# DLRM tower: six picked tables with three-deep one-hot buffers, layer work moved among the transposes, chunk-by-chunk last layer 1, and a reordered layer 2

A Trainium2 kernel in raw Bass, reviewed for correctness before it was run.

## The reference

~~~python
import numpy as np
import jax
import jax.numpy as jnp
def _softmax(x, axis=-1):
    return jax.nn.softmax(x, axis=axis)
def _gelu(x):
    return jax.nn.gelu(x, approximate=True)
def _silu(x):
    return jax.nn.silu(x)
def _sigmoid(x):
    return jax.nn.sigmoid(x)
def _layernorm(x, axis=-1, eps=1e-05):
    m = jnp.mean(x, axis=axis, keepdims=True)
    v = jnp.var(x, axis=axis, keepdims=True)
    return (x - m) / jnp.sqrt(v + eps)
def _scatter_add(tgt, idx, src, axis=0):
    return tgt.at[idx].add(src)
def _segment_sum(src, seg, n):
    return jax.ops.segment_sum(src, seg, n)
kernel_name = 'mk_dlrm_tower_d1_rec_r8_4334e6'
def setup_inputs(seed: int=0):
    np.random.seed(seed)
    _w = jnp.asarray
    def _rec_inputs():
        import jax
        import jax.numpy as jnp
        _tk = jax.random.key(seed)
        dense_ctx = jax.random.normal(jax.random.fold_in(_tk, 190), (512, 16), jnp.float32)
        ids = jnp.stack([jax.random.randint(jax.random.fold_in(_tk, 200 + f), (512,), 0, v, jnp.int32) for f, v in enumerate([125000, 12500, 12500, 1250, 12500, 1000, 12500, 1250, 1250, 12500, 1000, 12500, 1000, 1250, 12500, 1250, 1250, 1250, 1250, 12500, 1250, 1250, 1250, 1000, 1000, 1000, 1250])], axis=1)
        tbl_0 = 0.05 * jax.random.normal(jax.random.fold_in(_tk, 500 + 0), (125000, 128), jnp.float32)
        tbl_1 = 0.05 * jax.random.normal(jax.random.fold_in(_tk, 500 + 1), (12500, 128), jnp.float32)
        tbl_2 = 0.05 * jax.random.normal(jax.random.fold_in(_tk, 500 + 2), (12500, 128), jnp.float32)
        tbl_3 = 0.05 * jax.random.normal(jax.random.fold_in(_tk, 500 + 3), (1250, 128), jnp.float32)
        tbl_4 = 0.05 * jax.random.normal(jax.random.fold_in(_tk, 500 + 4), (12500, 128), jnp.float32)
        tbl_5 = 0.05 * jax.random.normal(jax.random.fold_in(_tk, 500 + 5), (1000, 128), jnp.float32)
        tbl_6 = 0.05 * jax.random.normal(jax.random.fold_in(_tk, 500 + 6), (12500, 128), jnp.float32)
        tbl_7 = 0.05 * jax.random.normal(jax.random.fold_in(_tk, 500 + 7), (1250, 128), jnp.float32)
        tbl_8 = 0.05 * jax.random.normal(jax.random.fold_in(_tk, 500 + 8), (1250, 128), jnp.float32)
        tbl_9 = 0.05 * jax.random.normal(jax.random.fold_in(_tk, 500 + 9), (12500, 128), jnp.float32)
        tbl_10 = 0.05 * jax.random.normal(jax.random.fold_in(_tk, 500 + 10), (1000, 128), jnp.float32)
        tbl_11 = 0.05 * jax.random.normal(jax.random.fold_in(_tk, 500 + 11), (12500, 128), jnp.float32)
        tbl_12 = 0.05 * jax.random.normal(jax.random.fold_in(_tk, 500 + 12), (1000, 128), jnp.float32)
        tbl_13 = 0.05 * jax.random.normal(jax.random.fold_in(_tk, 500 + 13), (1250, 128), jnp.float32)
        tbl_14 = 0.05 * jax.random.normal(jax.random.fold_in(_tk, 500 + 14), (12500, 128), jnp.float32)
        tbl_15 = 0.05 * jax.random.normal(jax.random.fold_in(_tk, 500 + 15), (1250, 128), jnp.float32)
        tbl_16 = 0.05 * jax.random.normal(jax.random.fold_in(_tk, 500 + 16), (1250, 128), jnp.float32)
        tbl_17 = 0.05 * jax.random.normal(jax.random.fold_in(_tk, 500 + 17), (1250, 128), jnp.float32)
        tbl_18 = 0.05 * jax.random.normal(jax.random.fold_in(_tk, 500 + 18), (1250, 128), jnp.float32)
        tbl_19 = 0.05 * jax.random.normal(jax.random.fold_in(_tk, 500 + 19), (12500, 128), jnp.float32)
        tbl_20 = 0.05 * jax.random.normal(jax.random.fold_in(_tk, 500 + 20), (1250, 128), jnp.float32)
        tbl_21 = 0.05 * jax.random.normal(jax.random.fold_in(_tk, 500 + 21), (1250, 128), jnp.float32)
        tbl_22 = 0.05 * jax.random.normal(jax.random.fold_in(_tk, 500 + 22), (1250, 128), jnp.float32)
        tbl_23 = 0.05 * jax.random.normal(jax.random.fold_in(_tk, 500 + 23), (1000, 128), jnp.float32)
        tbl_24 = 0.05 * jax.random.normal(jax.random.fold_in(_tk, 500 + 24), (1000, 128), jnp.float32)
        tbl_25 = 0.05 * jax.random.normal(jax.random.fold_in(_tk, 500 + 25), (1000, 128), jnp.float32)
        tbl_26 = 0.05 * jax.random.normal(jax.random.fold_in(_tk, 500 + 26), (1250, 128), jnp.float32)
        _rk = jax.random.fold_in(_tk, 7)
        W_top1 = 0.0521996 * jax.random.normal(jax.random.fold_in(_tk, 801), (367, 512), jnp.float32)
        W_top2 = 0.0441942 * jax.random.normal(jax.random.fold_in(_tk, 802), (512, 256), jnp.float32)
        W_top3 = 0.0625 * jax.random.normal(jax.random.fold_in(_tk, 803), (256, 1), jnp.float32)
        b_top1 = jnp.zeros((512,), jnp.float32)
        b_top2 = jnp.zeros((256,), jnp.float32)
        return (dense_ctx, ids, tbl_0, tbl_1, tbl_2, tbl_3, tbl_4, tbl_5, tbl_6, tbl_7, tbl_8, tbl_9, tbl_10, tbl_11, tbl_12, tbl_13, tbl_14, tbl_15, tbl_16, tbl_17, tbl_18, tbl_19, tbl_20, tbl_21, tbl_22, tbl_23, tbl_24, tbl_25, tbl_26, W_top1, b_top1, W_top2, b_top2, W_top3)
    dense_ctx, ids, tbl_0, tbl_1, tbl_2, tbl_3, tbl_4, tbl_5, tbl_6, tbl_7, tbl_8, tbl_9, tbl_10, tbl_11, tbl_12, tbl_13, tbl_14, tbl_15, tbl_16, tbl_17, tbl_18, tbl_19, tbl_20, tbl_21, tbl_22, tbl_23, tbl_24, tbl_25, tbl_26, W_top1, b_top1, W_top2, b_top2, W_top3 = _rec_inputs()
    def _L0_rec_setup():
        import jax, jax.numpy as jnp
        import numpy as np
        NUM_FEATURES = 27
        EMBED_DIM = 128
        BATCH = 4096
        key = jax.random.key(seed)
        inputs = jax.random.normal(key, (BATCH, NUM_FEATURES, EMBED_DIM), dtype=jnp.float32)
        return {'inputs': inputs}
    _L0_rec_all = _L0_rec_setup()
    _L0_rec_in = {k: v for k, v in _L0_rec_all.items() if k in ()}
    del _L0_rec_all
    return {'dense_ctx': dense_ctx, 'ids': ids, 'tbl_0': tbl_0, 'tbl_1': tbl_1, 'tbl_2': tbl_2, 'tbl_3': tbl_3, 'tbl_4': tbl_4, 'tbl_5': tbl_5, 'tbl_6': tbl_6, 'tbl_7': tbl_7, 'tbl_8': tbl_8, 'tbl_9': tbl_9, 'tbl_10': tbl_10, 'tbl_11': tbl_11, 'tbl_12': tbl_12, 'tbl_13': tbl_13, 'tbl_14': tbl_14, 'tbl_15': tbl_15, 'tbl_16': tbl_16, 'tbl_17': tbl_17, 'tbl_18': tbl_18, 'tbl_19': tbl_19, 'tbl_20': tbl_20, 'tbl_21': tbl_21, 'tbl_22': tbl_22, 'tbl_23': tbl_23, 'tbl_24': tbl_24, 'tbl_25': tbl_25, 'tbl_26': tbl_26, 'W_top1': W_top1, 'b_top1': b_top1, 'W_top2': W_top2, 'b_top2': b_top2, 'W_top3': W_top3}
def reference(dense_ctx, ids, tbl_0, tbl_1, tbl_2, tbl_3, tbl_4, tbl_5, tbl_6, tbl_7, tbl_8, tbl_9, tbl_10, tbl_11, tbl_12, tbl_13, tbl_14, tbl_15, tbl_16, tbl_17, tbl_18, tbl_19, tbl_20, tbl_21, tbl_22, tbl_23, tbl_24, tbl_25, tbl_26, W_top1, b_top1, W_top2, b_top2, W_top3):
    import jax
    import jax.numpy as jnp
    def _L0_rec_ref(inputs):
        import jax, jax.numpy as jnp
        import numpy as np
        NUM_FEATURES = 27
        EMBED_DIM = 128
        BATCH = 4096
        interactions = jnp.einsum('bnd,bmd->bnm', inputs, inputs)
        n = inputs.shape[1]
        i, j = jnp.triu_indices(n, k=1)
        return interactions[:, i, j]
    e = jnp.stack([tbl_0[ids[:, 0]], tbl_1[ids[:, 1]], tbl_2[ids[:, 2]], tbl_3[ids[:, 3]], tbl_4[ids[:, 4]], tbl_5[ids[:, 5]], tbl_6[ids[:, 6]], tbl_7[ids[:, 7]], tbl_8[ids[:, 8]], tbl_9[ids[:, 9]], tbl_10[ids[:, 10]], tbl_11[ids[:, 11]], tbl_12[ids[:, 12]], tbl_13[ids[:, 13]], tbl_14[ids[:, 14]], tbl_15[ids[:, 15]], tbl_16[ids[:, 16]], tbl_17[ids[:, 17]], tbl_18[ids[:, 18]], tbl_19[ids[:, 19]], tbl_20[ids[:, 20]], tbl_21[ids[:, 21]], tbl_22[ids[:, 22]], tbl_23[ids[:, 23]], tbl_24[ids[:, 24]], tbl_25[ids[:, 25]], tbl_26[ids[:, 26]]], axis=1)
    z = _L0_rec_ref(e)
    z = z.reshape(z.shape[0], -1)
    h = jnp.concatenate([z, dense_ctx], axis=1)
    h = jnp.maximum(h @ W_top1 + b_top1, 0.0)
    h = jnp.maximum(h @ W_top2 + b_top2, 0.0)
    y = h @ W_top3
    return y
_drawn_inputs = setup_inputs
def setup_inputs(seed=0):
    import zlib
    import numpy as np
    out = dict(_drawn_inputs(seed))
    spreads = {'b_top1': (0.0, 0.1), 'b_top2': (0.0, 0.1)}
    factors = {}
    for name, (base, spread) in spreads.items():
        noise = np.random.default_rng([zlib.crc32(name.encode()), seed]).standard_normal(out[name].shape)
        drawn = base * np.exp(spread * noise) if base else spread * noise
        out[name] = jnp.asarray(drawn.astype(out[name].dtype))
    for name, factor in factors.items():
        out[name] = (out[name] * factor).astype(out[name].dtype)
    return out
~~~

## The kernel before

This version passed the check below.

~~~python
import concourse.bass as bass
from concourse import mybir
from contextlib import ExitStack
def dlrm_tower(nc, dense_rows, ids, picked_ids, gathered_tables, picked_tables,
               w1_chunks, b1_cols, w2, b2_cols, w3_cols, out):
    fp32 = mybir.dt.float32
    bf16 = mybir.dt.bfloat16
    fp16 = mybir.dt.float16
    i32 = mybir.dt.int32
    ALU = mybir.AluOpType
    ACT = mybir.ActivationFunctionType
    P = 128
    B, FG = ids.shape
    FP = picked_ids.shape[0]
    F = FG + FP
    D = gathered_tables[0].shape[1]
    T = B // P
    S = 4
    G = P // S
    Q = 32
    QUADS = [list(range(f, min(f + 4, FG))) for f in range(0, FG, 4)]
    NQ = len(QUADS)
    GB = 4
    GU = 2 * GB
    U = G // GU
    J = F - 1
    W = (J - TAIL) // 2
    DN = dense_rows.shape[0]
    BLOCK_ROWS = [W * W, W * W, W * W, J * TAIL]
    ROWS = BLOCK_ROWS[:3] + [BLOCK_ROWS[3] + DN]
    NC = len(ROWS)
    N1 = w2.shape[0] // P
    N2 = w2.shape[1] // P
    V = 125
    CH = [t.shape[0] // V for t in picked_tables]
    CM = max(CH)
    ctx = ExitStack()
    with ctx:
        def sb(name, shape, dt=fp32):
            return ctx.enter_context(nc.sbuf_tensor(name, shape, dt))
        def pb(name, shape, dt=fp32):
            return ctx.enter_context(nc.psum_tensor(name, shape, dt))
        def sem(name):
            return ctx.enter_context(nc.semaphore(name))
        ids_sb = sb("ids_sb", [P, T, FG], i32)
        pick_ids = sb("pick_ids", [V, FP, B], i32)
        pick_half = sb("pick_half", [V, 2, B], fp16)
        row_int = sb("row_int", [V, 2, CM], i32)
        row_no = sb("row_no", [V, 2, CM])
        table = sb("table", [V, 2, CM, D])
        parts = sb("parts", [V, 2, 3, CM, D], bf16)
        hot = sb("hot", [V, 2, CM, B], bf16)
        ident = sb("ident", [P, P])
        rows = sb("rows", [P, 2, FG, D])
        ET = sb("ET", [P, T, G, S, Q])
        gram = sb("gram", [P, 2, J, G])
        zT = sb("zT", [P, T, NC, P])
        w1_sb = sb("w1_sb", [P, NC, N1 * P])
        w2_sb = sb("w2_sb", [P, N1, N2 * P])
        w3_sb = sb("w3_sb", [P, N2])
        b1_sb = sb("b1_sb", [P, N1])
        b2_sb = sb("b2_sb", [P, N2])
        h1 = sb("h1", [P, N1, P])
        h2 = sb("h2", [P, N2, P])
        y_sb = sb("y_sb", [1, B])
        psT = pb("psT", [P, 2, 4, P])
        psG = pb("psG", [P, 2, 2, 512])
        psH = pb("psH", [P, 2, 4, P])
        psY = psH[0:1, 0, 3, :]
        psP = psG[:, :, 0, :]
        blocks = nc.dram_tensor("pair_blocks", (T, 2, P, W * G), fp32, kind="Internal").ap()
        tail = nc.dram_tensor("pair_tail", (T, P, TAIL * G), fp32, kind="Internal").ap()
        ids_in = sem("ids_in")
        ident_zero = sem("ident_zero")
        ident_ready = sem("ident_ready")
        pad_zero = sem("pad_zero")
        w1_in = sem("w1_in")
        w2_in = sem("w2_in")
        small_in = sem("small_in")
        dense_in = sem("dense_in")
        gathered = [[sem(f"gathered_{t}_{q}") for q in range(NQ)] for t in range(T)]
        pick_ids_in = [sem(f"pick_ids_in_{k}") for k in range(FP)]
        row_int_ready = sem("row_int_ready")
        row_no_ready = sem("row_no_ready")
        table_in = [sem(f"table_in_{k}") for k in range(FP)]
        half_ready = sem("half_ready")
        hot_ready = sem("hot_ready")
        high_ready = sem("high_ready")
        rest_ready = sem("rest_ready")
        middle_ready = sem("middle_ready")
        low_ready = sem("low_ready")
        filled = sem("filled")
        picked = sem("picked")
        picked_out = sem("picked_out")
        et_dve = sem("et_dve")
        et_act = sem("et_act")
        multiplied = sem("multiplied")
        gram_dve = sem("gram_dve")
        gram_act = sem("gram_act")
        blocks_out = [sem(f"blocks_out_{t}") for t in range(T)]
        tail_out = [sem(f"tail_out_{t}") for t in range(T)]
        blocks_in = [sem(f"blocks_in_{t}") for t in range(T)]
        tail_in = [sem(f"tail_in_{t}") for t in range(T)]
        l1_done = sem("l1_done")
        l2_done = sem("l2_done")
        l3_done = sem("l3_done")
        h1_dve = sem("h1_dve")
        h1_act = sem("h1_act")
        h2_dve = sem("h2_dve")
        h2_act = sem("h2_act")
        y_ready = sem("y_ready")
        out_done = sem("out_done")
        BY_DVE = [n >= NQ and n % 2 == 0 for n in range(T * NQ)]
        def wait_copied(eng, n):
            if sum(BY_DVE[:n]):
                eng.wait_ge(et_dve, sum(BY_DVE[:n]))
            if n - sum(BY_DVE[:n]):
                eng.wait_ge(et_act, n - sum(BY_DVE[:n]))
        def quad_views(n):
            fs = QUADS[n % NQ]
            return (ET[:, n // NQ, :, :, fs[0]:fs[-1] + 1],
                    psT[:, n % 2, 0:len(fs), :].rearrange("d f (s g) -> d g s f", s=S))
        def unit_views(m, s):
            t, u = divmod(m, U)
            src = psG[Q * s:Q * (s + 1), m % 2, :, 0:GB * S * J].rearrange(
                "i b (g c) -> i b g c", c=S * J)[:, :, :, J * s:J * (s + 1)]
            dst = gram[Q * s:Q * (s + 1), t % 2, :, GU * u:GU * (u + 1)].rearrange("i j (b g) -> i b g j", g=GB)
            return dst, src
        block = ctx.enter_context(nc.Block())
        @block.sync
        def _(sp):
            sp.dma_start(ids_sb[:, :, :], ids.rearrange("(t p) f -> p t f", p=P)).then_inc(ids_in, 16)
            for k in range(FP):
                if k >= 2:
                    sp.wait_ge(low_ready, k - 1)
                sp.dma_start(table[:, k % 2, 0:CH[k], :],
                             picked_tables[k].rearrange("(p c) d -> p c d", c=CH[k])).then_inc(table_in[k], 16)
            sp.dma_start(w1_sb[:, :, :], w1_chunks).then_inc(w1_in, 16)
            sp.dma_start(zT[BLOCK_ROWS[3]:ROWS[3], :, 3, :],
                         dense_rows.rearrange("k (t p) -> k t p", p=P)).then_inc(dense_in, 16)
            sp.dma_start(w2_sb[:, :, :], w2.rearrange("(k p) n -> p k n", p=P)).then_inc(w2_in, 16)
            sp.dma_start(b1_sb[:, :], b1_cols).then_inc(small_in, 16)
            sp.dma_start(b2_sb[:, :], b2_cols).then_inc(small_in, 16)
            sp.dma_start(w3_sb[:, :], w3_cols).then_inc(small_in, 16)
            def read_rows(t, c, block, i0, ni, w, landed):
                src = block.rearrange("(s i) (j g) -> s i j g", s=S, g=G)[:, i0:i0 + ni, :, :].rearrange(
                    "s i j g -> (i j) s g")
                sp.dma_start(zT[0:ni * w, t, c, :].rearrange("r (s g) -> r s g", s=S), src).then_inc(landed, 16)
            for t in range(T):
                sp.wait_ge(gram_dve, U * (t + 1))
                sp.wait_ge(gram_act, U * (t + 1))
                sp.dma_start(blocks[t].rearrange("b p c -> p b c"),
                             gram[:, t % 2, 0:2 * W, :].rearrange("p (b j) g -> p b (j g)", b=2)
                             ).then_inc(blocks_out[t], 16)
                sp.dma_start(tail[t], gram[:, t % 2, 2 * W:J, :].rearrange("p j g -> p (j g)")
                             ).then_inc(tail_out[t], 16)
                sp.wait_ge(blocks_out[t], 16)
                read_rows(t, 0, blocks[t, 0], 0, W, W, blocks_in[t])
                read_rows(t, 1, blocks[t, 1], 0, W, W, blocks_in[t])
                read_rows(t, 2, blocks[t, 1], W, W, W, blocks_in[t])
                sp.wait_ge(tail_out[t], 16)
                read_rows(t, 3, tail[t], 0, J, TAIL, tail_in[t])
            sp.wait_ge(y_ready, T)
            sp.dma_start(out.rearrange("b o -> o b"), y_sb[:, :]).then_inc(out_done, 16)
            sp.wait_ge(out_done, 16)
        @block.gpsimd
        def _(pool):
            pool.memset(ident[:, :], 0.0).then_inc(ident_zero, 1)
            pool.wait_ge(ident_zero, 1)
            pool.affine_select(out=ident[:, :], in_=ident[:, :], compare_op=ALU.not_equal, fill=1.0, base=0,
                               pattern=[[-1, P]], channel_multiplier=1).then_inc(ident_ready, 1)
            pool.iota(row_int[:, 0, :], pattern=[[1, CM]], base=0, channel_multiplier=min(CH)).then_inc(row_int_ready, 1)
            pool.iota(row_int[:, 1, :], pattern=[[1, CM]], base=0, channel_multiplier=max(CH)).then_inc(row_int_ready, 1)
            pool.wait_ge(ids_in, 16)
            for t in range(T):
                if t >= 2:
                    pool.wait_ge(filled, NQ * (t - 1))
                for q in range(NQ):
                    for f in QUADS[q]:
                        pool.indirect_dma_start(
                            out=rows[:, t % 2, f, :], out_offset=None, in_=gathered_tables[f],
                            in_offset=bass.IndirectOffsetOnAxis(ap=ids_sb[:, t, f:f + 1], axis=0),
                        ).then_inc(gathered[t][q], 16)
        @block.tensor
        def _(pe):
            def transposes(n):
                t, q = divmod(n, NQ)
                pe.wait_ge(gathered[t][q], 16 * len(QUADS[q]))
                if n >= 2:
                    wait_copied(pe, n - 1)
                for x, f in enumerate(QUADS[q]):
                    last = pe.transpose(psT[:, n % 2, x, :], rows[:, t % 2, f, :], ident[:, :])
                last.then_inc(filled, 1)
            def pick(k):
                if k >= 2:
                    pe.wait_ge(picked_out, k - 1)
                for x, ready in enumerate((high_ready, middle_ready, low_ready)):
                    pe.wait_ge(ready, k + 1)
                    for c in range(CH[k]):
                        if x == 0:
                            pe.wait_ge(hot_ready, sum(CH[:k]) + c + 1)
                        last = pe.matmul(psP[:, k % 2, :], parts[:, k % 2, x, c, :], hot[:, k % 2, c, :],
                                         start=x == 0 and c == 0, stop=x == 2 and c == CH[k] - 1)
                last.then_inc(picked, 1)
            def product_unit(m):
                t, u = divmod(m, U)
                if m >= 2:
                    pe.wait_ge(gram_dve, m - 1)
                    pe.wait_ge(gram_act, m - 1)
                for x in range(GU):
                    group = ET[:, t, GU * u + x, :, :]
                    o = psG[:, m % 2, x // GB, S * J * (x % GB):S * J * (x % GB + 1)]
                    last = pe.matmul(o, group.rearrange("d s f -> d (s f)"), group[:, :, 1:F], start=True, stop=True)
                last.then_inc(multiplied, 1)
            def layer1(t):
                pe.wait_ge(blocks_in[t], 48)
                pe.wait_ge(tail_in[t], 16)
                if t == 0:
                    pe.wait_ge(w1_in, 16)
                    pe.wait_ge(dense_in, 16)
                else:
                    pe.wait_ge(y_ready, t)
                    pe.wait_ge(h2_act, t)
                for n in range(N1):
                    for c in range(NC):
                        last = pe.matmul(psH[:, n // 2, n % 2, :], w1_sb[0:ROWS[c], c, P * n:P * (n + 1)],
                                         zT[0:ROWS[c], t, c, :], start=c == 0, stop=c == NC - 1)
                    if n % 2 == 1:
                        last.then_inc(l1_done, 1)
            def layer2(t):
                if t == 0:
                    pe.wait_ge(w2_in, 16)
                pe.wait_ge(h1_dve, 2 * (t + 1))
                pe.wait_ge(h1_act, 2 * (t + 1))
                for n in range(N2):
                    for k in range(N1):
                        last = pe.matmul(psH[:, n, 2, :], w2_sb[:, k, P * n:P * (n + 1)], h1[:, k, :],
                                         start=k == 0, stop=k == N1 - 1)
                    last.then_inc(l2_done, 1)
            def layer3(t):
                if t == 0:
                    pe.wait_ge(small_in, 48)
                pe.wait_ge(h2_dve, t + 1)
                pe.wait_ge(h2_act, t + 1)
                for k in range(N2):
                    last = pe.matmul(psY, w3_sb[:, k:k + 1], h2[:, k, :], start=k == 0, stop=k == N2 - 1)
                last.then_inc(l3_done, 1)
            pe.wait_ge(ident_ready, 1)
            for x in range(max(FP, NQ)):
                if x < FP:
                    pick(x)
                if x < NQ:
                    transposes(x)
            pe.wait_ge(pad_zero, T)
            for t in range(T):
                wait_copied(pe, NQ * (t + 1))
                if t == 0:
                    pe.wait_ge(picked_out, FP)
                for u in range(U):
                    product_unit(U * t + u)
                if t >= 1:
                    layer1(t - 1)
                if t < T - 1:
                    for q in range(NQ):
                        transposes(NQ * (t + 1) + q)
                        if t >= 1 and q in LAYER_AFTER:
                            (layer2, layer3)[LAYER_AFTER.index(q)](t - 1)
            layer2(T - 2)
            layer3(T - 2)
            layer1(T - 1)
            layer2(T - 1)
            layer3(T - 1)
        @block.vector
        def _(dve):
            def quad_copy(n):
                if BY_DVE[n]:
                    dve.wait_ge(filled, n + 1)
                    dve.tensor_copy(*quad_views(n)).then_inc(et_dve, 1)
            def make_hot(k):
                dve.wait_ge(pick_ids_in[k], 16)
                dve.tensor_copy(pick_half[:, k % 2, :], pick_ids[:, k, :]).then_inc(half_ready, 1)
                dve.wait_ge(half_ready, k + 1)
                if k >= 2:
                    dve.wait_ge(picked, k - 1)
                for c in range(CH[k]):
                    no = row_no[:, int(CH[k] != min(CH)), c:c + 1]
                    dve.tensor_scalar(hot[:, k % 2, c, :], pick_half[:, k % 2, :], no, None, ALU.is_equal
                                      ).then_inc(hot_ready, 1)
            def split_rest(k):
                whole = table[:, k % 2, 0:CH[k], :]
                dve.wait_ge(high_ready, k + 1)
                dve.tensor_tensor(whole, whole, parts[:, k % 2, 0, 0:CH[k], :], ALU.subtract).then_inc(rest_ready, 1)
            def split_low(k):
                dve.wait_ge(middle_ready, k + 1)
                dve.tensor_tensor(parts[:, k % 2, 2, 0:CH[k], :], table[:, k % 2, 0:CH[k], :],
                                  parts[:, k % 2, 1, 0:CH[k], :], ALU.subtract).then_inc(low_ready, 1)
            def unit_copies(m):
                if m // U >= 2:
                    dve.wait_ge(blocks_out[m // U - 2], 16)
                    dve.wait_ge(tail_out[m // U - 2], 16)
                dve.wait_ge(multiplied, m + 1)
                dve.tensor_copy(*unit_views(m, 0))
                dve.tensor_copy(*unit_views(m, 1)).then_inc(gram_dve, 1)
            def relu1(t):
                dve.wait_ge(l1_done, 2 * t + 1)
                for n in range(2):
                    dve.tensor_scalar(h1[:, n, :], psH[:, n // 2, n % 2, :], b1_sb[:, n:n + 1], 0.0, ALU.add, ALU.max
                                      ).then_inc(h1_dve, 1)
            def relu2(t):
                dve.wait_ge(l2_done, N2 * t + 1)
                dve.tensor_scalar(h2[:, 0, :], psH[:, 0, 2, :], b2_sb[:, 0:1], 0.0, ALU.add, ALU.max
                                  ).then_inc(h2_dve, 1)
            def take_y(t):
                dve.wait_ge(l3_done, t + 1)
                dve.tensor_copy(y_sb[:, P * t:P * (t + 1)], psY).then_inc(y_ready, 1)
            dve.wait_ge(row_int_ready, 2)
            dve.tensor_copy(row_no[:, :, :], row_int[:, :, :]).then_inc(row_no_ready, 1)
            dve.wait_ge(row_no_ready, 1)
            for k in range(FP):
                make_hot(k)
                split_rest(k)
                split_low(k)
                if 1 <= k <= T:
                    dve.memset(ET[:, k - 1, :, :, F:Q].rearrange("d g s f -> d (g s) f"), 0.0).then_inc(pad_zero, 1)
            dve.wait_ge(small_in, 48)
            for t in range(T):
                for u in range(U):
                    unit_copies(U * t + u)
                if t >= 1:
                    relu1(t - 1)
                if t < T - 1:
                    for q in range(NQ):
                        quad_copy(NQ * (t + 1) + q)
                        if t >= 1 and q in LAYER_AFTER:
                            (relu2, take_y)[LAYER_AFTER.index(q)](t - 1)
            relu2(T - 2)
            take_y(T - 2)
            relu1(T - 1)
            relu2(T - 1)
            take_y(T - 1)
        @block.scalar
        def _(act):
            def quad_copy(n):
                if not BY_DVE[n]:
                    act.wait_ge(filled, n + 1)
                    act.copy(*quad_views(n)).then_inc(et_act, 1)
            def pick_copy(k):
                act.wait_ge(picked, k + 1)
                act.copy(ET[:, :, :, :, FG + k], psP[:, k % 2, :].rearrange("d (t s g) -> d t g s", t=T, s=S)
                         ).then_inc(picked_out, 1)
            def split(k):
                whole = table[:, k % 2, 0:CH[k], :]
                act.wait_ge(table_in[k], 16)
                if k >= 2:
                    act.wait_ge(picked, k - 1)
                act.copy(parts[:, k % 2, 0, 0:CH[k], :], whole).then_inc(high_ready, 1)
                act.wait_ge(rest_ready, k + 1)
                act.copy(parts[:, k % 2, 1, 0:CH[k], :], whole).then_inc(middle_ready, 1)
            def unit_copies(m):
                if m // U >= 2:
                    act.wait_ge(blocks_out[m // U - 2], 16)
                    act.wait_ge(tail_out[m // U - 2], 16)
                act.wait_ge(multiplied, m + 1)
                act.copy(*unit_views(m, 2))
                act.copy(*unit_views(m, 3)).then_inc(gram_act, 1)
            def relu1(t):
                act.wait_ge(l1_done, 2 * t + 2)
                for n in range(2, 4):
                    act.activation(h1[:, n, :], psH[:, n // 2, n % 2, :], ACT.Relu, bias=b1_sb[:, n:n + 1]).then_inc(h1_act, 1)
            def relu2(t):
                act.wait_ge(l2_done, N2 * (t + 1))
                act.activation(h2[:, 1, :], psH[:, 1, 2, :], ACT.Relu, bias=b2_sb[:, 1:2]).then_inc(h2_act, 1)
            for k in range(FP):
                act.dma_start(pick_ids[:, k, :], picked_ids[k].partition_broadcast(V)).then_inc(pick_ids_in[k], 16)
            split(0)
            for x in range(max(FP, NQ)):
                if x + 1 < FP:
                    split(x + 1)
                if x < FP:
                    pick_copy(x)
                if x < NQ:
                    quad_copy(x)
            act.wait_ge(small_in, 48)
            for t in range(T):
                for u in range(U):
                    unit_copies(U * t + u)
                if t >= 1:
                    relu1(t - 1)
                if t < T - 1:
                    for q in range(NQ):
                        quad_copy(NQ * (t + 1) + q)
                        if t >= 1 and q == LAYER_AFTER[0]:
                            relu2(t - 1)
            relu2(T - 2)
            relu1(T - 1)
            relu2(T - 1)
def feature_order(sizes, picked):
    by_size = sorted(range(len(sizes)), key=lambda f: (-sizes[f], f))
    gather, pick = by_size[:-picked], by_size[-picked:]
    return gather, pick
def chunk_rows(features, n_dense):
    n = len(features)
    w = (n - 1 - TAIL) // 2
    def pair(i, j):
        a, b = sorted((features[i], features[j]))
        return a * n - a * (a + 1) // 2 + b - a - 1 if i < j else -1
    chunks = [[pair(i, j) for i in range(w) for j in range(1, w + 1)],
              [pair(i, j) for i in range(w) for j in range(w + 1, 2 * w + 1)],
              [pair(i, j) for i in range(w, 2 * w) for j in range(w + 1, 2 * w + 1)],
              [pair(i, j) for i in range(n - 1) for j in range(n - TAIL, n)]]
    chunks[3] += [n * (n - 1) // 2 + x for x in range(n_dense)]
    return [c + [-1] * (128 - len(c)) for c in chunks]
PICKED = 7
TAIL = 4
LAYER_AFTER = [1, 3]
def kernel(**inputs):
    import numpy as np
    import concourse.bacc as bacc
    from concourse.bass_utils import run_bass_kernel_spmd
    def columns(v):
        return np.ascontiguousarray(np.asarray(v).reshape(-1, 128).T)
    ids = np.asarray(inputs["ids"])
    n_dense = inputs["dense_ctx"].shape[1]
    gather, pick = feature_order([inputs[f"tbl_{f}"].shape[0] for f in range(ids.shape[1])], PICKED)
    w1 = np.asarray(inputs["W_top1"])
    w1_chunks = np.zeros((128, 4, w1.shape[1]), w1.dtype)
    for c, chunk in enumerate(chunk_rows(gather + pick, n_dense)):
        for p, row in enumerate(chunk):
            if row >= 0:
                w1_chunks[p, c] = w1[row]
    arrays = {
        "in_dense": np.ascontiguousarray(np.asarray(inputs["dense_ctx"]).T),
        "in_ids": np.ascontiguousarray(ids[:, gather]),
        "in_picked_ids": np.ascontiguousarray(ids[:, pick].T),
        "in_w1": w1_chunks,
        "in_b1": columns(inputs["b_top1"]),
        "in_w2": np.ascontiguousarray(inputs["W_top2"]),
        "in_b2": columns(inputs["b_top2"]),
        "in_w3": columns(inputs["W_top3"]),
    }
    for f in gather + pick:
        arrays[f"in_tbl_{f}"] = np.ascontiguousarray(inputs[f"tbl_{f}"])
    nc = bacc.Bacc("TRN2", target_bir_lowering=False, num_devices=1)
    aps = {name: nc.dram_tensor(name, a.shape, mybir.dt.from_np(a.dtype), kind="ExternalInput").ap()
           for name, a in arrays.items()}
    out = nc.dram_tensor("out_y", (ids.shape[0], 1), mybir.dt.float32, kind="ExternalOutput").ap()
    dlrm_tower(nc, aps["in_dense"], aps["in_ids"], aps["in_picked_ids"],
               [aps[f"in_tbl_{f}"] for f in gather], [aps[f"in_tbl_{f}"] for f in pick],
               aps["in_w1"], aps["in_b1"], aps["in_w2"], aps["in_b2"], aps["in_w3"], out)
    r = run_bass_kernel_spmd(nc, [arrays], core_ids=[0])
    return r.results[0]["out_y"]
~~~

## The change

The change shortens the serial parts of the kernel. Picking only the six 1000-row tables makes every table eight chunks, which leaves SBUF for three buffers of `parts` and `hot`, and the one-hot work is split around `split_rest`. Layers 1, 2 and 3 of the previous tile now run between the transposes. The last tile's layer 1 runs chunk by chunk into the four free `psG` banks as each DMA lands, and layer 2 consumes each `h1` block as soon as its relu is done.

~~~diff
--- before.py
+++ after.py
@@ -30,11 +30,13 @@
     ROWS = BLOCK_ROWS[:3] + [BLOCK_ROWS[3] + DN]
     NC = len(ROWS)
     N1 = w2.shape[0] // P
     N2 = w2.shape[1] // P
+    ORDER = [0, 2, 1, 3]
     V = 125
     CH = [t.shape[0] // V for t in picked_tables]
     CM = max(CH)
+    BUFS = 3 if CM <= 8 else 2
     ctx = ExitStack()
     with ctx:
         def sb(name, shape, dt=fp32):
             return ctx.enter_context(nc.sbuf_tensor(name, shape, dt))
@@ -47,10 +49,10 @@
         pick_half = sb("pick_half", [V, 2, B], fp16)
         row_int = sb("row_int", [V, 2, CM], i32)
         row_no = sb("row_no", [V, 2, CM])
         table = sb("table", [V, 2, CM, D])
-        parts = sb("parts", [V, 2, 3, CM, D], bf16)
-        hot = sb("hot", [V, 2, CM, B], bf16)
+        parts = sb("parts", [V, BUFS, 3, CM, D], bf16)
+        hot = sb("hot", [V, BUFS, CM, B], bf16)
         ident = sb("ident", [P, P])
         rows = sb("rows", [P, 2, FG, D])
         ET = sb("ET", [P, T, G, S, Q])
         gram = sb("gram", [P, 2, J, G])
@@ -66,8 +68,10 @@
         psT = pb("psT", [P, 2, 4, P])
         psG = pb("psG", [P, 2, 2, 512])
         psH = pb("psH", [P, 2, 4, P])
         psY = psH[0:1, 0, 3, :]
+        def h1_psum(t, n):
+            return psG[:, n // 2, n % 2, 0:P] if t == T - 1 else psH[:, n // 2, n % 2, :]
         psP = psG[:, :, 0, :]
         blocks = nc.dram_tensor("pair_blocks", (T, 2, P, W * G), fp32, kind="Internal").ap()
         tail = nc.dram_tensor("pair_tail", (T, P, TAIL * G), fp32, kind="Internal").ap()
         ids_in = sem("ids_in")
@@ -98,10 +102,9 @@
         gram_dve = sem("gram_dve")
         gram_act = sem("gram_act")
         blocks_out = [sem(f"blocks_out_{t}") for t in range(T)]
         tail_out = [sem(f"tail_out_{t}") for t in range(T)]
-        blocks_in = [sem(f"blocks_in_{t}") for t in range(T)]
-        tail_in = [sem(f"tail_in_{t}") for t in range(T)]
+        chunk_in = [[sem(f"chunk_in_{t}_{c}") for c in range(NC)] for t in range(T)]
         l1_done = sem("l1_done")
         l2_done = sem("l2_done")
         l3_done = sem("l3_done")
         h1_dve = sem("h1_dve")
@@ -141,12 +144,13 @@
             sp.dma_start(w2_sb[:, :, :], w2.rearrange("(k p) n -> p k n", p=P)).then_inc(w2_in, 16)
             sp.dma_start(b1_sb[:, :], b1_cols).then_inc(small_in, 16)
             sp.dma_start(b2_sb[:, :], b2_cols).then_inc(small_in, 16)
             sp.dma_start(w3_sb[:, :], w3_cols).then_inc(small_in, 16)
-            def read_rows(t, c, block, i0, ni, w, landed):
+            def read_rows(t, c, block, i0, ni, w):
                 src = block.rearrange("(s i) (j g) -> s i j g", s=S, g=G)[:, i0:i0 + ni, :, :].rearrange(
                     "s i j g -> (i j) s g")
-                sp.dma_start(zT[0:ni * w, t, c, :].rearrange("r (s g) -> r s g", s=S), src).then_inc(landed, 16)
+                sp.dma_start(zT[0:ni * w, t, c, :].rearrange("r (s g) -> r s g", s=S), src
+                             ).then_inc(chunk_in[t][c], 16)
             for t in range(T):
                 sp.wait_ge(gram_dve, U * (t + 1))
                 sp.wait_ge(gram_act, U * (t + 1))
                 sp.dma_start(blocks[t].rearrange("b p c -> p b c"),
@@ -154,13 +158,13 @@
                              ).then_inc(blocks_out[t], 16)
                 sp.dma_start(tail[t], gram[:, t % 2, 2 * W:J, :].rearrange("p j g -> p (j g)")
                              ).then_inc(tail_out[t], 16)
                 sp.wait_ge(blocks_out[t], 16)
-                read_rows(t, 0, blocks[t, 0], 0, W, W, blocks_in[t])
-                read_rows(t, 1, blocks[t, 1], 0, W, W, blocks_in[t])
-                read_rows(t, 2, blocks[t, 1], W, W, W, blocks_in[t])
+                read_rows(t, 0, blocks[t, 0], 0, W, W)
+                read_rows(t, 1, blocks[t, 1], 0, W, W)
+                read_rows(t, 2, blocks[t, 1], W, W, W)
                 sp.wait_ge(tail_out[t], 16)
-                read_rows(t, 3, tail[t], 0, J, TAIL, tail_in[t])
+                read_rows(t, 3, tail[t], 0, J, TAIL)
             sp.wait_ge(y_ready, T)
             sp.dma_start(out.rearrange("b o -> o b"), y_sb[:, :]).then_inc(out_done, 16)
             sp.wait_ge(out_done, 16)
         @block.gpsimd
@@ -198,9 +202,9 @@
                     pe.wait_ge(ready, k + 1)
                     for c in range(CH[k]):
                         if x == 0:
                             pe.wait_ge(hot_ready, sum(CH[:k]) + c + 1)
-                        last = pe.matmul(psP[:, k % 2, :], parts[:, k % 2, x, c, :], hot[:, k % 2, c, :],
+                        last = pe.matmul(psP[:, k % 2, :], parts[:, k % BUFS, x, c, :], hot[:, k % BUFS, c, :],
                                          start=x == 0 and c == 0, stop=x == 2 and c == CH[k] - 1)
                 last.then_inc(picked, 1)
             def product_unit(m):
                 t, u = divmod(m, U)
@@ -212,10 +216,10 @@
                     o = psG[:, m % 2, x // GB, S * J * (x % GB):S * J * (x % GB + 1)]
                     last = pe.matmul(o, group.rearrange("d s f -> d (s f)"), group[:, :, 1:F], start=True, stop=True)
                 last.then_inc(multiplied, 1)
             def layer1(t):
-                pe.wait_ge(blocks_in[t], 48)
-                pe.wait_ge(tail_in[t], 16)
+                for c in range(NC):
+                    pe.wait_ge(chunk_in[t][c], 16)
                 if t == 0:
                     pe.wait_ge(w1_in, 16)
                     pe.wait_ge(dense_in, 16)
                 else:
@@ -226,18 +230,28 @@
                         last = pe.matmul(psH[:, n // 2, n % 2, :], w1_sb[0:ROWS[c], c, P * n:P * (n + 1)],
                                          zT[0:ROWS[c], t, c, :], start=c == 0, stop=c == NC - 1)
                     if n % 2 == 1:
                         last.then_inc(l1_done, 1)
+            def last_layer1(c):
+                if c == 0:
+                    pe.wait_ge(gram_dve, U * T)
+                    pe.wait_ge(gram_act, U * T)
+                pe.wait_ge(chunk_in[T - 1][c], 16)
+                for n in ORDER:
+                    last = pe.matmul(psG[:, n // 2, n % 2, 0:P], w1_sb[0:ROWS[c], c, P * n:P * (n + 1)],
+                                     zT[0:ROWS[c], T - 1, c, :], start=c == 0, stop=c == NC - 1)
+                    if c == NC - 1:
+                        last.then_inc(l1_done, 1)
             def layer2(t):
                 if t == 0:
                     pe.wait_ge(w2_in, 16)
-                pe.wait_ge(h1_dve, 2 * (t + 1))
-                pe.wait_ge(h1_act, 2 * (t + 1))
-                for n in range(N2):
-                    for k in range(N1):
+                for k in ORDER:
+                    pe.wait_ge(h1_dve if k < 2 else h1_act, 2 * t + 1 + k % 2)
+                    for n in range(N2):
                         last = pe.matmul(psH[:, n, 2, :], w2_sb[:, k, P * n:P * (n + 1)], h1[:, k, :],
-                                         start=k == 0, stop=k == N1 - 1)
-                    last.then_inc(l2_done, 1)
+                                         start=k == ORDER[0], stop=k == ORDER[-1])
+                        if k == ORDER[-1]:
+                            last.then_inc(l2_done, 1)
             def layer3(t):
                 if t == 0:
                     pe.wait_ge(small_in, 48)
                 pe.wait_ge(h2_dve, t + 1)
@@ -257,55 +271,56 @@
                 if t == 0:
                     pe.wait_ge(picked_out, FP)
                 for u in range(U):
                     product_unit(U * t + u)
-                if t >= 1:
-                    layer1(t - 1)
                 if t < T - 1:
                     for q in range(NQ):
                         transposes(NQ * (t + 1) + q)
                         if t >= 1 and q in LAYER_AFTER:
-                            (layer2, layer3)[LAYER_AFTER.index(q)](t - 1)
+                            (layer1, layer2, layer3)[LAYER_AFTER.index(q)](t - 1)
+            layer1(T - 2)
             layer2(T - 2)
+            last_layer1(0)
+            last_layer1(1)
             layer3(T - 2)
-            layer1(T - 1)
+            last_layer1(2)
+            last_layer1(3)
             layer2(T - 1)
             layer3(T - 1)
         @block.vector
         def _(dve):
             def quad_copy(n):
                 if BY_DVE[n]:
                     dve.wait_ge(filled, n + 1)
                     dve.tensor_copy(*quad_views(n)).then_inc(et_dve, 1)
-            def make_hot(k):
+            def halve(k):
                 dve.wait_ge(pick_ids_in[k], 16)
                 dve.tensor_copy(pick_half[:, k % 2, :], pick_ids[:, k, :]).then_inc(half_ready, 1)
                 dve.wait_ge(half_ready, k + 1)
-                if k >= 2:
-                    dve.wait_ge(picked, k - 1)
-                for c in range(CH[k]):
+            def make_hot(k, chunks):
+                for c in chunks:
                     no = row_no[:, int(CH[k] != min(CH)), c:c + 1]
-                    dve.tensor_scalar(hot[:, k % 2, c, :], pick_half[:, k % 2, :], no, None, ALU.is_equal
+                    dve.tensor_scalar(hot[:, k % BUFS, c, :], pick_half[:, k % 2, :], no, None, ALU.is_equal
                                       ).then_inc(hot_ready, 1)
             def split_rest(k):
                 whole = table[:, k % 2, 0:CH[k], :]
                 dve.wait_ge(high_ready, k + 1)
-                dve.tensor_tensor(whole, whole, parts[:, k % 2, 0, 0:CH[k], :], ALU.subtract).then_inc(rest_ready, 1)
+                dve.tensor_tensor(whole, whole, parts[:, k % BUFS, 0, 0:CH[k], :], ALU.subtract).then_inc(rest_ready, 1)
             def split_low(k):
                 dve.wait_ge(middle_ready, k + 1)
-                dve.tensor_tensor(parts[:, k % 2, 2, 0:CH[k], :], table[:, k % 2, 0:CH[k], :],
-                                  parts[:, k % 2, 1, 0:CH[k], :], ALU.subtract).then_inc(low_ready, 1)
+                dve.tensor_tensor(parts[:, k % BUFS, 2, 0:CH[k], :], table[:, k % 2, 0:CH[k], :],
+                                  parts[:, k % BUFS, 1, 0:CH[k], :], ALU.subtract).then_inc(low_ready, 1)
             def unit_copies(m):
                 if m // U >= 2:
                     dve.wait_ge(blocks_out[m // U - 2], 16)
                     dve.wait_ge(tail_out[m // U - 2], 16)
                 dve.wait_ge(multiplied, m + 1)
                 dve.tensor_copy(*unit_views(m, 0))
                 dve.tensor_copy(*unit_views(m, 1)).then_inc(gram_dve, 1)
             def relu1(t):
-                dve.wait_ge(l1_done, 2 * t + 1)
                 for n in range(2):
-                    dve.tensor_scalar(h1[:, n, :], psH[:, n // 2, n % 2, :], b1_sb[:, n:n + 1], 0.0, ALU.add, ALU.max
+                    dve.wait_ge(l1_done, 2 * t + 1 + (2 * n if t == T - 1 else 0))
+                    dve.tensor_scalar(h1[:, n, :], h1_psum(t, n), b1_sb[:, n:n + 1], 0.0, ALU.add, ALU.max
                                       ).then_inc(h1_dve, 1)
             def relu2(t):
                 dve.wait_ge(l2_done, N2 * t + 1)
                 dve.tensor_scalar(h2[:, 0, :], psH[:, 0, 2, :], b2_sb[:, 0:1], 0.0, ALU.add, ALU.max
@@ -316,24 +331,27 @@
             dve.wait_ge(row_int_ready, 2)
             dve.tensor_copy(row_no[:, :, :], row_int[:, :, :]).then_inc(row_no_ready, 1)
             dve.wait_ge(row_no_ready, 1)
             for k in range(FP):
-                make_hot(k)
+                halve(k)
+                if k >= BUFS:
+                    dve.wait_ge(picked, k - BUFS + 1)
+                make_hot(k, range(CH[k] // 2))
                 split_rest(k)
+                make_hot(k, range(CH[k] // 2, CH[k]))
                 split_low(k)
                 if 1 <= k <= T:
                     dve.memset(ET[:, k - 1, :, :, F:Q].rearrange("d g s f -> d (g s) f"), 0.0).then_inc(pad_zero, 1)
             dve.wait_ge(small_in, 48)
             for t in range(T):
                 for u in range(U):
                     unit_copies(U * t + u)
-                if t >= 1:
-                    relu1(t - 1)
                 if t < T - 1:
                     for q in range(NQ):
                         quad_copy(NQ * (t + 1) + q)
                         if t >= 1 and q in LAYER_AFTER:
-                            (relu2, take_y)[LAYER_AFTER.index(q)](t - 1)
+                            (relu1, relu2, take_y)[LAYER_AFTER.index(q)](t - 1)
+            relu1(T - 2)
             relu2(T - 2)
             take_y(T - 2)
             relu1(T - 1)
             relu2(T - 1)
@@ -350,24 +368,24 @@
                          ).then_inc(picked_out, 1)
             def split(k):
                 whole = table[:, k % 2, 0:CH[k], :]
                 act.wait_ge(table_in[k], 16)
-                if k >= 2:
-                    act.wait_ge(picked, k - 1)
-                act.copy(parts[:, k % 2, 0, 0:CH[k], :], whole).then_inc(high_ready, 1)
+                if k >= BUFS:
+                    act.wait_ge(picked, k - BUFS + 1)
+                act.copy(parts[:, k % BUFS, 0, 0:CH[k], :], whole).then_inc(high_ready, 1)
                 act.wait_ge(rest_ready, k + 1)
-                act.copy(parts[:, k % 2, 1, 0:CH[k], :], whole).then_inc(middle_ready, 1)
+                act.copy(parts[:, k % BUFS, 1, 0:CH[k], :], whole).then_inc(middle_ready, 1)
             def unit_copies(m):
                 if m // U >= 2:
                     act.wait_ge(blocks_out[m // U - 2], 16)
                     act.wait_ge(tail_out[m // U - 2], 16)
                 act.wait_ge(multiplied, m + 1)
                 act.copy(*unit_views(m, 2))
                 act.copy(*unit_views(m, 3)).then_inc(gram_act, 1)
             def relu1(t):
-                act.wait_ge(l1_done, 2 * t + 2)
                 for n in range(2, 4):
-                    act.activation(h1[:, n, :], psH[:, n // 2, n % 2, :], ACT.Relu, bias=b1_sb[:, n:n + 1]).then_inc(h1_act, 1)
+                    act.wait_ge(l1_done, 2 * t + 2 + (2 * (n - 2) if t == T - 1 else 0))
+                    act.activation(h1[:, n, :], h1_psum(t, n), ACT.Relu, bias=b1_sb[:, n:n + 1]).then_inc(h1_act, 1)
             def relu2(t):
                 act.wait_ge(l2_done, N2 * (t + 1))
                 act.activation(h2[:, 1, :], psH[:, 1, 2, :], ACT.Relu, bias=b2_sb[:, 1:2]).then_inc(h2_act, 1)
             for k in range(FP):
@@ -383,15 +401,14 @@
             act.wait_ge(small_in, 48)
             for t in range(T):
                 for u in range(U):
                     unit_copies(U * t + u)
-                if t >= 1:
-                    relu1(t - 1)
                 if t < T - 1:
                     for q in range(NQ):
                         quad_copy(NQ * (t + 1) + q)
-                        if t >= 1 and q == LAYER_AFTER[0]:
-                            relu2(t - 1)
+                        if t >= 1 and q in LAYER_AFTER[:2]:
+                            (relu1, relu2)[LAYER_AFTER.index(q)](t - 1)
+            relu1(T - 2)
             relu2(T - 2)
             relu1(T - 1)
             relu2(T - 1)
 def feature_order(sizes, picked):
@@ -409,11 +426,11 @@
               [pair(i, j) for i in range(w, 2 * w) for j in range(w + 1, 2 * w + 1)],
               [pair(i, j) for i in range(n - 1) for j in range(n - TAIL, n)]]
     chunks[3] += [n * (n - 1) // 2 + x for x in range(n_dense)]
     return [c + [-1] * (128 - len(c)) for c in chunks]
-PICKED = 7
+PICKED = 6
 TAIL = 4
-LAYER_AFTER = [1, 3]
+LAYER_AFTER = [2, 3, 4]
 def kernel(**inputs):
     import numpy as np
     import concourse.bacc as bacc
     from concourse.bass_utils import run_bass_kernel_spmd
~~~

## The check

The check is the build for the chip, then a run in the instruction-level simulator with its race detector on. The run must end, and the outputs must be finite and agree with the reference within bounds. The ways it can end:

A. it passes
B. a data race: two accesses to the same memory (SBUF, PSUM or DRAM) that nothing orders, a PSUM bank conflict among them
C. a semaphore race: a wait that different increments can meet, or an increment or clear that is not ordered with a wait and can change what the wait sees
D. deadlock or hang: instructions wait on each other for ever, whether the build finds the cycle, the simulator stops, or the run times out
E. NaN or inf turns up in an output or on the way
F. wrong values: finite, but they differ from the reference by more than the check allows
G. a read of memory that was never written or still holds another tile's data, or an access out of bounds
H. the build refuses the kernel: no space, an operand or instruction that the hardware rules do not allow, or a check of the builder such as low-precision accumulation
I. the chip stops the program with an error

## The review, before the run

Sizes: PICKED = 6 gives FG = 21, FP = 6, CH = [8]*6, CM = 8, BUFS = 3, NQ = 6 (the last quad has one feature), T = 4, U = 4. SBUF use is about 186 KB per partition, under the roughly 208 KiB usable. PSUM is psT 2 + psG 4 + psH 2 = 8 banks. There are about 93 semaphores.

**Least trusted: `layer2` against `relu1` in the psH banks.** For t < T-1, layer 1 lands in `psH[:, n // 2, n % 2, :]`. Blocks n = 0,1 share bank 0 and n = 2,3 share bank 1. Layer 2 writes `psH[:, n, 2, :]`, which is slot 2 of those same two banks.

The old code waited for `h1_dve` and `h1_act` at 2*(t+1) before its first matmul, so every relu1 read had ended. The new code waits inside `for k in ORDER`. For k = 0 the only wait is `h1_dve >= 2*t + 1`, meaning the first DVE relu alone. PE then writes bank 0 (n = 0) and bank 1 (n = 1).

Three reads may still be running:
- DVE reads `psH[:, 0, 1, :]` in bank 0.
- ACT reads `psH[:, 1, 0, :]` and `psH[:, 1, 1, :]` in bank 1.

All of these cover 128 partitions, so every quadrant is shared. The bytes differ but the banks do not. The Trainium skill's PSUM page says two engines on one bank and quadrant collide even at different addresses.

For t = 0 and 1, four transposes sit between the layers. Their `wait_copied` covers quad copies issued before relu1, so it orders nothing here.

For t = 2, `layer1(T - 2)` is followed directly by `layer2(T - 2)`. DVE was released at l1_done = 5, halfway through layer 1, so `h1_dve >= 5` is probably already met. ACT starts on bank 1 only at l1_done = 6, the last layer 1 matmul. The overlap is therefore real in time, not just a missing edge.

`h1_psum` gives only the last tile its own banks, so the early start is safe for t = 3 alone. Values would still be right, because layer 1's groups are closed and `start` clears bits, not data.

**Checked and safe**
- `parts`/`hot` reuse: slot k%3 was last read by pick(k-3). Both writers wait `picked >= k - BUFS + 1` = k-2.
- `table` keeps two slots: SP waits `low_ready >= k-1`, and split_low follows both ACT reads.
- `pick_half`: hot(k-2) precedes split_rest(k-1), whose round trip through ACT precedes halve(k).
- `hot_ready`: 4 + 4 increments per table, in the order PE counts them. The second half needs only high_ready from ACT, so there is no cycle.
- `pad_zero`: k = 1..4 gives 4 increments, and FP = 6 covers them.
- `l1_done`: 6 after tile 2, then 7, 8, 9, 10 for n = 0, 2, 1, 3. DVE waits 7 and 9; ACT waits 8 and 10.
- `l2_done`: two per tile, n = 0 first. The waits 2t+1 and 2t+2 match.
- `last_layer1`: four open groups in four separate psG banks, after both gram counts reach 16. `layer3(T - 2)` between them uses psH.
- `layer2(T - 1)` waits `h1_dve >= 7`, which follows take_y(2) on DVE, so psY's bank is free.
- `h1` reuse: relu1(t) waits on l1_done, issued after layer2(t-1). `h2` follows the same pattern.
- `chunk_in`: one DMA per semaphore. w1 and the dense rows were already waited for in layer1(0).
- Transposes 12..17 with layers after q = 2, 3, 4: all three engines meet in the same order, so no deadlock.
- Single-feature quad: waits 16, with matching [d, g, s, 1] views.
- Indices and numerics: row p*8 + c is below 1000, exact in fp16; the three-part bf16 split is unchanged. `chunk_rows` follows the new feature order.

A passes only if the detector compares bytes and not banks.

A 0.20, B 0.70, C 0.02, D 0.02, E 0.005, F 0.02, G 0.01, H 0.02, I 0.005
Forecast: B.

## The result

The version failed with a data race.

~~~text
PsumBankConflict: PSUM bank conflict (core 0): PE WRITE(psH) and the earlier DVE READ(psH) both use PSUM bank 6, partitions 0-31, and nothing orders them: the earlier instruction is DVE instruction #94 and engine PE is only synchronized with DVE instructions through #93. Two engines may not access one 2048-byte PSUM bank within the same 32-partition quadrant at the same time, reads included and whether or not their bytes overlap (here partitions 0-127 on DVE and 0-127 on PE): the bank is one single-ported RAM per partition and the hardware does not arbitrate. On trn2 the NEFF runs to completion and NRT reports TRAINIUM_NC_ERROR_TYPE_PSUM_COLLISION (NRT_EXEC_COMPLETED_WITH_ERR, code 1004), a colliding read can return corrupted data and a colliding Activation or DVE write is mostly dropped; measured for every pairing of a PE write, an Activation read or write and a DVE read or write in one block, clean across quadrants and across banks. Order the two with a semaphore wait, or put them on different banks. (neuron-cc's scheduler fences such pairs, in a pass concourse does not run; Tile serializes the accesses to each PSUM bank.)
Prior Instruction I-1198 : DVE TensorScalarPtr wait:S[l1_done]>=1 out=[dt.float32@h1_set+128:[[512, 128], [1, 128]]] in=[dt.float32@psH_set+128:[[1024, 128], [1, 128]], dt.float32@b1_sb_set+1:[[4, 128], [1, 1]], 0] op0=AluOpType.add reverse0=False op1=AluOpType.max reverse1=False apply_transpose=False is_tensor_scalar_addr=False is_scalar_tensor_tensor=False is_tensor_tensor_scan=False negate_second_output=False  update:S[h1_dve]++1
Current Instruction I-794 :  PE Matmult wait:S[h1_dve]>=1 out=[dt.float32@psH_set+256:[[1024, 128], [1, 128]]] in=[dt.float32@h1_set:[[512, 128], [1, 128]], dt.float32@w2_sb_set:[[1024, 128], [1, 128]]] start_tensor_calc=True stop_tensor_calc=False tile_size=(128, 128) tile_position=(0, 0) 
Prior Instruction Traceback:
  File 
~~~

## The repair

A later version passed the same check. Against the failing version:

~~~diff
--- before.py
+++ after.py
@@ -244,6 +244,9 @@
             def layer2(t):
                 if t == 0:
                     pe.wait_ge(w2_in, 16)
+                if t < T - 1:
+                    pe.wait_ge(h1_dve, 2 * (t + 1))
+                    pe.wait_ge(h1_act, 2 * (t + 1))
                 for k in ORDER:
                     pe.wait_ge(h1_dve if k < 2 else h1_act, 2 * t + 1 + k % 2)
                     for n in range(N2):
~~~

## Why

**The fault.** For every tile except the last, layer 1 and layer 2 share the two psH banks. psT takes two banks and psG four, so psH is banks 6 and 7.

Layer 1 blocks n = 0, 1 lie in bank 6 and n = 2, 3 in bank 7, by `psH[:, n // 2, n % 2, :]`. Layer 2 writes `psH[:, n, 2, :]`: bank 6 for n = 0 and bank 7 for n = 1.

The old `layer2` waited for `h1_dve` and `h1_act` at `2 * (t + 1)` before any matmul. So all four relu reads had finished. The change replaced that with a wait inside the k loop:

`pe.wait_ge(h1_dve if k < 2 else h1_act, 2 * t + 1 + k % 2)`

This is enough for the data in `h1[:, k, :]`. It is not enough for the banks, because each k writes both of them.

**The message.** The PE instruction waits on `S[h1_dve]>=1`. It writes `psH_set+256` from `h1_set` and `w2_sb_set` at offset 0, with start set. That is `layer2(0)`, k = 0, n = 0, in bank 6.

The DVE instruction waits on `S[l1_done]>=1`, writes `h1_set+128` and reads `psH_set+128`. That is `relu1(0)`, n = 1, also in bank 6.

The DVE count agrees, counting compute instructions from 1:
- `row_no` copy: 1.
- Six tables of 1 + 8 + 1 + 1 = 11: 67.
- Four memsets: 71.
- Eight gram copies in trip t = 0: 79.
- Quad copies 6, 8, 10: 82.
- Eight gram copies in trip t = 1: 90.
- Quad copies 12 and 14: 92.

`relu1(0)` follows q = 2, so n = 0 is #93 and n = 1 is #94. A wait for `h1_dve` at 1 covers DVE instructions through #93 and not #94, as the tool says.

The four transposes of quad 15 stand between `layer1(0)` and `layer2(0)`. Their `wait_copied` covers quads 0 to 13, all copied before `relu1(0)`, so it adds no edge.

The same loop leaves further pairs unordered, by reading:
- DVE's n = 1 read against the bank 6 write at k = 2.
- ACT's n = 2 read against the bank 7 write at k = 0.
- ACT's n = 3 read against the bank 7 writes at k = 0, 2 and 1.

The same holds for t = 1 and t = 2. The tool printed only the first pair.

**The repair.** Under `if t < T - 1:` it restores the two waits at `2 * (t + 1)` ahead of the loop. The increments sit on the relu instructions themselves, so for these tiles layer 2 makes its first write to psH after both DVE reads and both ACT reads are done. This is a real ordering and cures the fault.

For those tiles the waits inside the loop become redundant, since `2 * t + 1 + k % 2` never exceeds 2t + 2. There `ORDER` still sets the order of the matmuls, their start and stop flags and the place of the `l2_done` increments.

For t = T - 1, `last_layer1` puts layer 1 in psG and `h1_psum` makes the relus read it there, so layer 2 may write psH while psG is read. The early start survives there.

`BUFS`, the split of `make_hot`, `chunk_in`, `last_layer1`, `PICKED` and `LAYER_AFTER` are untouched by the repair, and the repaired version passes with them. They did not cause this failure.

**Not settled.** The message shows a missing order, not that the two accesses overlapped in time. The traceback is cut off. Whether the ACT pairs, or t = 1 and t = 2, would have been reported alone was not run.

## On a chip

Yes, whenever the accesses coincide: the Trainium skill's PSUM page says the hardware neither arbitrates nor stalls, the run ends with status 1004, and a colliding read mostly returns wrong data, which here would enter `h1`. The tool message agrees, saying that a colliding read can return corrupted data. Whether this schedule makes them coincide on a chip is not shown; by reading, the likeliest place is ACT's bank 7 reads at t = 2, which the last matmul of `layer1(T - 2)` releases and `layer2(T - 2)` follows directly.

## The review in hindsight

The review was right on letter and cause. The deciding step was to check the new wait in `layer2` against the banks instead of the bytes: "PE then writes bank 0 (n = 0) and bank 1 (n = 1)" while "DVE reads `psH[:, 0, 1, :]` in bank 0". That is the printed pair, with psH's bank 0 being the tool's bank 6. Its remark that `wait_copied` "orders nothing here" is what leaves the t = 0 case open, and t = 0 is where the tool stopped.

It put the weight on t = 2 as the overlap that is "real in time". The check needed no overlap, only a missing edge, so it failed at the first `layer2`.

One real flaw: "Values would still be right, because layer 1's groups are closed and `start` clears bits, not data." This covers the has_written rule only. By the skill page the review itself cites, a read that collides with a PE write mostly returns wrong data on the chip, so right values cannot be promised there.

## What to carry to other kernels

When one wait for a whole group is split into waits per block, check it twice: once for the data each step reads, and once for every PSUM bank each step reads or writes. A wait that covers the operand just produced does not by itself cover other reads of the same bank, whether by another engine or by a later instruction of the same engine, and reads count even at other columns. Where layer 1 and layer 2 use different banks, as for the last tile here, this conflict is absent, but the earlier users of the written banks still have to be checked; where they share a bank and quadrant, keep the full wait.
